# A change to a kernel

A Trainium2 kernel in raw Bass. Each change is traced through the code before it is run; then its result is given, and at the end why.

## The inputs

From the reference program:

~~~python
kernel_name = 'mk_perceiver_d2_seqx_r8_c82c2b'
~~~

The reference program's inputs, by name, type and shape:

~~~text
x: float32 [128, 32, 128]
ctx_768: float32 [128, 257, 96]
L0_xattn_Wq: float32 [128, 1024]
L0_xattn_Wk: float32 [96, 1024]
L0_xattn_Wv: float32 [96, 1024]
L0_xattn_Wo: float32 [1024, 128]
L0_xattn_bo: float32 [128]
L0_attn_Wq: float32 [128, 16, 64]
L0_attn_Wk: float32 [128, 16, 64]
L0_attn_Wv: float32 [128, 16, 64]
L0_attn_Wo: float32 [16, 64, 128]
L0_attn_proj: float32 [64, 64]
L0_attn_W1: float32 [128, 512]
L0_attn_b1: float32 [512]
L0_attn_W2: float32 [512, 128]
L0_attn_b2: float32 [128]
L0_attn_ln1_g: float32 [128]
L0_attn_ln1_b: float32 [128]
L0_attn_ln2_g: float32 [128]
L0_attn_ln2_b: float32 [128]
L0_ffn_gate_w: float32 [8, 128]
L0_ffn_w1: float32 [8, 128, 128]
L0_ffn_b1: float32 [8, 128]
L0_ffn_w2: float32 [8, 128, 128]
L0_ffn_b2: float32 [8, 128]
L0_ffn_w3: float32 [8, 128, 128]
L0_ffn_b3: float32 [8, 128]
L0_ffn_sw1: float32 [256, 128]
L0_ffn_sw2: float32 [256, 128]
L0_ffn_sw3: float32 [128, 256]
L1_xattn_q_w: float32 [128, 128]
L1_xattn_q_b: float32 [128]
L1_xattn_kv_w: float32 [96, 256]
L1_xattn_kv_b: float32 [256]
L1_xattn_proj_w: float32 [128, 128]
L1_xattn_proj_b: float32 [128]
L1_attn_Wq: float32 [128, 128]
L1_attn_Wk: float32 [128, 128]
L1_attn_Wv: float32 [128, 128]
L1_attn_Wo: float32 [128, 128]
L1_attn_bo: float32 [128]
L1_ffn_gate_w: float32 [32, 128]
L1_ffn_expert_gate: float32 [32, 64, 128]
L1_ffn_expert_up: float32 [32, 64, 128]
L1_ffn_expert_down: float32 [32, 128, 64]
L1_ffn_shared_gate_w: float32 [64, 128]
L1_ffn_shared_up_w: float32 [64, 128]
L1_ffn_shared_down_w: float32 [128, 64]
~~~

## The kernel

This version passes the check below. Parts that the changes do not touch are left out, as marked.

~~~python
from contextlib import ExitStack
import numpy as np
import concourse.bass as bass
from concourse import mybir
F32 = mybir.dt.float32
F32R = mybir.dt.float32r
ACT = mybir.ActivationFunctionType
ALU = mybir.AluOpType
AX = mybir.AxisListType
B, N, D = 128, 32, 128
P = 128
T = B * N // P
# ... lines 13 to 17 left out
NQ = 3
# ... lines 19 to 39 left out
class Core:
    def __init__(self, nc, ctx):
# ... lines 42 to 50 left out
        self.ident = sb("ident", [P, P])
        self.sems = []
        self.ps = ctx.enter_context(nc.psum_tensor("ps", [P, 8, 512], F32))
# ... lines 54 to 95 left out
def stage_xattn(nc, k, w, ctx_q, ctx_k, ctx_l, last_mask, scratch, next_loads, x_dram, ident):
    name = "l0"
    with ExitStack() as ctx:
# ... lines 99 to 105 left out
        ps = k.ps
# ... lines 107 to 128 left out
        S_B, T_B, A_B, O_B, X_AT = 0, 4, 6, 7, NQ * P
# ... lines 130 to 133 left out
        out_mm, x_ok, steps, last_ok = sem("out_mm"), sem("x_ok"), sem("steps"), sem("last_ok")
# ... lines 135 to 138 left out
        block = ctx.enter_context(nc.Block())
# ... lines 140 to 148 left out
        def _(sp):
# ... lines 150 to 162 left out
            sp.dma_start(k.ident[:, :], ident).then_inc(w_in, 16)
# ... lines 164 to 191 left out
        def _(pe):
            def turn_x(t):
                pe.wait_ge(xn_ok, t + 1)
                nc.tensor.transpose(ps[:, O_B, X_AT:X_AT + P], xn[:, :], k.ident[:, :]).then_inc(xt_mm, 1)
# ... lines 196 to 219 left out
            def make_chunks():
# ... lines 221 to 223 left out
                for h in range(H):
                    c, q, i, r = h // 2, 64 * (h % 2), h % HG, N * (h // HG)
                    for n in range(NQ):
                        bank = T_B + 2 * (i % 2) + n // 2
                        at_n = (2 * (n % 2) + i // 2) * D
                        last_i = nc.tensor.matmul(ps[r:r + N, bank, at_n:at_n + D], wvT[q:q + 64, c, N * n:N * n + N],
# ... lines 230 to 240 left out
            def sum_heads(n, j, t):
                if n == 0:
                    pe.wait_ge(o_sb, 4 * t + 5)
                    pe.wait_ge(x_ok, t + 1)
# ... lines 245 to 253 left out
            def turn_probs(t, b, has_query):
# ... lines 255 to 258 left out
                for kt in range(2):
                    for hg in range(HG):
                        last_i = nc.tensor.transpose(ps[:, T_B + kt, hg * P:hg * P + P],
                                                     probs[:, b, hg, kt * P:kt * P + P], k.ident[:, :])
                    last_i.then_inc(t_mm, 1)
            def weigh_ctx(v, b, j):
# ... lines 265 to 267 left out
                for c in range(NQ):
                    for kt in range(2):
                        at_k = (b * 2 + kt) * C + N * c
                        for hg in range(HG):
                            last_i = nc.tensor.matmul(ps[N * hg:N * hg + N, O_B, c * P:c * P + P],
# ... lines 273 to 330 left out
        def _(dve):
            def turned(t):
                dve.wait_ge(xt_mm, t + 1)
                nc.vector.tensor_copy(xnT[:, :], ps[:, O_B, X_AT:X_AT + P]).then_inc(xt_sb, 1)
            def moved(v, b, j):
                dve.wait_ge(o_mm, v + 1)
                nc.vector.tensor_copy(oT[:, j, :, b, :], ps[:, O_B, 0:NQ * P].rearrange("c (h n) -> c h n", n=N)
# ... lines 338 to 355 left out
            def residual(t):
                dve.wait_ge(out_mm, t + 1)
                add_to_x_and_count(nc, k, chain, t, ps[:, A_B, 0:D], bo[:, :]).then_inc(x_ok, 1)
# ... lines 359 to 388 left out
            dve.sem_inc(x_ok, 1)
# ... lines 390 to 468 left out
        def _(pool):
            def normal(u, b, j):
                pool.wait_ge(rd_ok, u + 1)
                pr = probs[:, b, :, 0:NK - 1]
                nc.gpsimd.tensor_tensor(pr, pr, rden[:, b, :, None].to_broadcast([P, HG, NK - 1]),
                                        ALU.mult).then_inc(norm_ok, 1)
                nc.gpsimd.tensor_tensor(last_p[:, j, HG * b:HG * b + HG], probs[:, b, :, NK - 1], rden[:, b, :],
                                        ALU.mult).then_inc(lp_ok, 1)
            def spread_last(t, j):
                pool.wait_ge(lt_ok, t + 1)
                nc.gpsimd.tensor_tensor(last_bd[:, j, :, :], last_pT[:, None, :].to_broadcast([P, SEQ, N]),
                                        last_m[:, :, None].to_broadcast([P, SEQ, N]), ALU.mult).then_inc(last_ok, 1)
            def tile(t, j, fills, first=False, x_after=True, last=False):
                for b in range(SEQ):
                    normal(4 * t + b, b, j)
                    if b == 0 and not first:
                        spread_last(t - 1, 1 - j)
            nc.gpsimd.memset(last_w[:, :, :], 0.0).then_inc(cleared, 1)
            pool.wait_ge(m_in, 16)
            pool.wait_ge(lp_set, 1)
            tiles(pool, tile)
            spread_last(T - 1, (T - 1) % 2)
def stage_heads(nc, k, w, ctx_t, ctx_l, last_mask, scratch, next_loads):
    name = "l1"
    with ExitStack() as ctx:
        sb = lambda n, s: ctx.enter_context(nc.sbuf_tensor(f"{name}_{n}", s, F32))
        sem = lambda n: k.sem(f"{name}_{n}")
        ps = k.ps
# ... lines 497 to 514 left out
            def _(sp):
                for dst, src in loads:
                    sp.dma_start(dst[:], src).then_inc(w_in, 16)
                sp.wait_ge(w_in, 16 * len(loads))
            @block.vector
            def _(dve):
                dve.wait_ge(w_in, 16 * len(loads))
                nc.vector.tensor_tensor(wohm[:, :, :], wo[:, None, :].to_broadcast([P, H, D]),
                                        hm[:, :, None].to_broadcast([P, H, D]), ALU.mult).then_inc(masked, 1)
                nc.vector.tensor_tensor(wom[:, :, :], wo[:, None, :].to_broadcast([P, HG, D]),
                                        hm4[:, :, None].to_broadcast([P, HG, D]), ALU.mult)
                nc.vector.tensor_scalar(qbs[:, :], qb[:, :], scale, None, ALU.mult)
            @block.tensor
            def _(pe):
                pe.wait_ge(w_in, 16 * len(loads))
                nc.tensor.matmul(ps[:, 0, 0:B], va[:, :], ctxl[:, :], start=True, stop=True).then_inc(made, 1)
                nc.tensor.matmul(ps[:, 1, 0:B], ka[:, :], ctxl[:, :], start=True, stop=True).then_inc(made, 1)
                pe.wait_ge(masked, 1)
                pe.wait_ge(v_ok, 1)
                for g in range(4):
                    nc.tensor.matmul(ps[:, 4 + g, :], vlast[:, :], wohm[:, HG * g:HG * g + HG, :],
                                     start=True, stop=True).then_inc(made, 1)
            @block.scalar
            def _(act):
                act.wait_ge(made, 1)
                nc.scalar.copy(vlast[:, :], ps[:, 0, 0:B]).then_inc(v_ok, 1)
                act.wait_ge(made, 2)
                nc.scalar.copy(klast[:, :], ps[:, 1, 0:B])
                for g in range(4):
                    act.wait_ge(made, 3 + g)
                    nc.scalar.copy(W[:, HG * g:HG * g + HG, :], ps[:, 4 + g, :].rearrange("p (c n) -> p c n", c=HG))
# ... lines 546 to 560 left out
        S_B, T_B, KV_B, O_B = 0, 4, 6, 7
        X_AT, Q_AT, OUT_AT = 0, P, 2 * P
# ... lines 563 to 567 left out
        lt_ok, last_ok, out_mm, x_ok = sem("lt_ok"), sem("last_ok"), sem("out_mm"), sem("x_ok")
# ... lines 569 to 571 left out
        block = ctx.enter_context(nc.Block())
# ... lines 573 to 581 left out
        def _(sp):
            def load(t, j):
                sp.dma_start(ctxT[0:C, j, :], ctx_t[bass.ds(t, 1), :, :].rearrange(
                    "t c n -> c (t n)")).then_inc(ctx_in[j], 16)
            load(0, 0)
            sp.dma_start(last_m[:, :], last_mask).then_inc(m_in, 16)
            sp.dma_start(scratch, W[:, :, :].rearrange("p h d -> p (h d)")).then_inc(w_out, 16)
            load(1, 1)
            sp.wait_ge(cleared, 1)
            sp.dma_start(last_w[SEQ * HG:SEQ * HG + 1, :, :], w["bo"]).then_inc(lw_in, 16)
            sp.wait_ge(w_out, 16)
            for h4 in range(HG):
                for b in range(SEQ):
                    row = N * h4 + HG * b
                    sp.dma_start(last_w[row:row + HG, :, :],
                                 scratch.rearrange("(t b) (g h d) -> b h g t d", b=SEQ, g=HG, h=HG)[b, h4]
                                 ).then_inc(lw_in, 16)
            for dst, src in next_loads:
                sp.dma_start(dst[:], src).then_inc(next_in, 16)
            with sp.Fori(1, T // 2) as i:
                for j in range(2):
                    sp.wait_ge(kv_mm, 4 * (2 * i + j) - 4)
                    load(2 * i + j, j)
            sp.wait_ge(next_in, 16 * len(next_loads))
        @block.tensor
        def _(pe):
            def turn_x(t):
                pe.wait_ge(xn_ok, t + 1)
                nc.tensor.transpose(ps[:, T_B, X_AT:X_AT + P], xn[:, :], k.ident[:, :]).then_inc(xt_mm, 1)
# ... lines 611 to 628 left out
            def turn_probs(v, b):
                pe.wait_ge(norm_ok, v + 1)
                for kt in range(2):
                    for hg in range(HG):
                        last_i = nc.tensor.transpose(ps[:, T_B + kt, hg * P:hg * P + P],
                                                     probs[:, b, hg, kt * P:kt * P + P], k.ident[:, :])
                    last_i.then_inc(t_mm, 1)
            def values(v, b, j, o_free=True):
                if o_free:
                    pe.wait_ge(o_sb, v)
                for kt in range(2):
                    for hg in range(HG):
                        at_v = V_AT + kt * P + N * hg
                        last_i = nc.tensor.matmul(ps[N * hg:N * hg + N, O_B, 0:P], kv[:, j, b, at_v:at_v + N],
# ... lines 643 to 654 left out
            def tile(t, j, fills, first=False, x_after=True, last=False):
                for b in range(SEQ):
# ... lines 657 to 681 left out
                    if b == 3 and not first:
                        pe.wait_ge(x_ok, t)
# ... lines 684 to 708 left out
        def _(dve):
# ... lines 710 to 724 left out
            def residual(t):
                dve.wait_ge(out_mm, t + 1)
                xt = at(k.x, t)
                nc.vector.tensor_tensor(xt, ps[:, T_B, OUT_AT:OUT_AT + D], xt, ALU.add).then_inc(x_ok, 1)
            def count(t):
                dve.wait_ge(x_ok, t + 1)
# ... lines 731 to 762 left out
        def _(act):
# ... lines 764 to 783 left out
            def store_o(v, b, j):
                act.wait_ge(o_mm, v + 1)
                nc.scalar.copy(oT[:, j, :, b, :], ps[:, O_B, 0:P].rearrange("p (h n) -> p h n", h=HG)).then_inc(o_sb, 1)
# ... lines 787 to 861 left out
def stage_performer(nc, k, bufs):
    dn = float(DH0) ** -0.25
    with ExitStack() as ctx:
        sb = lambda n, s: ctx.enter_context(nc.sbuf_tensor(f"enc_{n}", s, F32))
        ps = k.ps
# ... lines 867 to 870 left out
        with ExitStack() as att:
# ... lines 872 to 904 left out
            X_B, PAIRS = 6, (0, 4, 2)
# ... lines 906 to 925 left out
            def _(pe):
# ... lines 927 to 933 left out
                def turn_in(g):
# ... lines 935 to 937 left out
                    for n in range(4):
                        last = nc.tensor.transpose(ps[:, X_B + g % 2, n * P:n * P + P], xn4[:, g % 2, n, :], k.ident[:, :])
# ... lines 940 to 952 left out
                def largest_row():
                    pe.wait_ge(fin, 1)
                    nc.tensor.transpose(ps[0:1, X_B, 0:P], rowmax[:, :], k.ident[:, :]).then_inc(made, 1)
# ... lines 956 to 964 left out
                def turn(pair, src, sem):
                    for c in range(8):
                        last = nc.tensor.transpose(ps[:, pair + c // 4, (c % 4) * P:(c % 4) * P + P],
                                                   src[:, c * P:c * P + P], k.ident[:, :])
# ... lines 969 to 1188 left out
            def _(pool):
                def step(t, j, has):
                    if has(1):
                        if has(-1):
                            pool.wait_ge(v_mm, t)
                        nc.gpsimd.tensor_copy(xt[:, 1 - j, :, :], xs[:, bass.ds(t + 1, 1), :, :].rearrange(
                            "p t m q -> p (t m) q")).then_inc(xt_ok, 1)
                def halve(g):
                    pool.wait_ge(xf_ok, g + 1)
                    x4 = four(xf[:, g % 2, :])
                    nc.gpsimd.tensor_copy(group_of(0, g), x4).then_inc(xh_ok, 1)
                    pool.wait_ge(xh_ok, g + 1)
                    nc.gpsimd.tensor_tensor(group_of(1, g), x4, group_of(0, g).bitcast(F32), ALU.subtract).then_inc(xl_ok, 1)
                def halve_weights(n, w, src):
                    nc.gpsimd.tensor_copy(wide[:, 2 * w, :], src[:, :]).then_inc(halves, 1)
                    pool.wait_ge(halves, 2 * n + 1)
                    nc.gpsimd.tensor_tensor(wide[:, 2 * w + 1, :], src[:, :], wide[:, 2 * w, :].bitcast(F32),
                                            ALU.subtract).then_inc(halves, 1)
                for g in range(NG):
                    halve(g)
                    if 1 < g < 5:
                        halve_weights(g - 2, *((W_Q, bufs["wq"]), (W_K, bufs["wk"]), (W_V, bufs["wv"]))[g - 2])
                run(pool, step)
        with ExitStack() as net:
# ... lines 1213 to 1225 left out
            T_B, U_B, Y_B = 0, 2, 6
# ... lines 1227 to 1232 left out
            def _(pe):
                def turn(g, j):
                    pe.wait_ge(n_ok, PART * g + PART)
                    for n in range(PART):
                        last = nc.tensor.transpose(ps[:, T_B + j, n * P:n * P + P], n4[:, j, n, :], k.ident[:, :])
# ... lines 1238 to 1335 left out
            def _(act):
                rstd_act(nc, k, act, ln)
                def turned(g, j):
                    act.wait_ge(tr_mm, g + 1)
                    nc.scalar.copy(nT[:, j, :], ps[:, T_B + j, :]).then_inc(tr_ok, 1)
                def below(g, c):
                    if NF * g + c > 1:
                        act.wait_ge(m_ok, NF * g + c - 1)
                    act.wait_ge(up_mm, NF * g + c + 1)
                    nc.scalar.activation(low[:, c % 2, :], ps[:, U_B + c, :], ACT.Relu, bias=down_bias[:, c:c + 1],
                                         scale=-1.0).then_inc(low_ok, 1)
                def expo(g, c, reused):
                    act.wait_ge(low_ok, NF * g + c + 1)
                    if reused:
                        act.wait_ge(h_ok, NF * g + c - 1)
                    nc.scalar.activation(m[:, c % 2, :], low[:, c % 2, :], ACT.Exp, scale=-1.0).then_inc(m_ok, 1)
                def step(g, j, has):
                    if has(0):
                        for c in (0, 1):
                            below(g, c)
                        for c in (0, 1):
                            expo(g, c, has(-1))
                    if has(1):
                        turned(g + 1, 1 - j)
                    if has(0):
                        for c in (2, 3):
                            below(g, c)
                        for c in (2, 3):
                            expo(g, c, True)
                turned(0, 0)
                act.wait_ge(sum_ok, 3)
                groups(step)
            @block.gpsimd
            def _(pool):
                wide = [P, PART, D]
                def step(g, j, has):
                    if has(0):
                        pool.wait_ge(n_ok, PART * g + PART)
                        r, xs = part_of(res, g), part_of(k.x, g)
                        nc.gpsimd.tensor_tensor(r, n4[:, j, :, :], rows[:, 0:1, :].to_broadcast(wide),
                                                ALU.mult).then_inc(base_ok, 1)
                        pool.wait_ge(base_ok, 2 * g + 1)
                        pool.wait_ge(sum_ok, 5)
                        nc.gpsimd.tensor_tensor(r, r, row[:, None, :].to_broadcast(wide), ALU.add).then_inc(base_ok, 1)
                        nc.gpsimd.tensor_tensor(xs, xs, rows[:, 4:5, :].to_broadcast(wide), ALU.add)
                groups(step)
        with ExitStack() as end:
            sem = lambda n: k.sem(f"fin_{n}")
            PART = 4
            NG = T // PART
            n4 = end.enter_context(nc.sbuf_tensor("fin_n4", [P, 2, PART, D], F32))
# ... lines 1387 to 1392 stand in the diff
                act.wait_ge(sh_ok, 1)
                for g in range(NG):
                    if g > 1:
                        act.wait_ge(x_ok, g - 1)
                    for n in range(PART):
                        t = PART * g + n
                        last = nc.scalar.activation(n4[:, g % 2, n, :], res[:, t, :], ACT.Identity, bias=shift[:, t:t + 1],
                                                    scale=k.rstd[:, t:t + 1])
                    last.then_inc(n_ok, 1)
            @block.gpsimd
            def _(pool):
                for g in range(NG):
                    pool.wait_ge(n_ok, g + 1)
                    n = n4[:, g % 2, :, :]
                    nc.gpsimd.tensor_tensor(n, n, rows[:, 3:4, :].to_broadcast([P, PART, D]), ALU.mult).then_inc(g_ok, 1)
            @block.vector
            def _(dve):
                rstd_dve(nc, k, dve, ln, EPS_ENC)
                nc.vector.scalar_tensor_tensor(shift[:, :], k.mean[:, :], -1.0, k.rstd[:, :], ALU.mult,
                                               ALU.mult).then_inc(sh_ok, 1)
                for g in range(NG):
                    dve.wait_ge(g_ok, g + 1)
                    xs = k.x[:, PART * g:PART * g + PART, :]
                    nc.vector.tensor_tensor(xs, n4[:, g % 2, :, :], xs, ALU.add).then_inc(x_ok, 1)
                    dve.wait_ge(x_ok, g + 1)
# ... lines 1418 to 1423 stand in the diff
    nc.vector.tensor_tensor(gt, other, mine, ALU.is_gt)
    nc.vector.tensor_tensor(eq, other, mine, ALU.is_equal).then_inc(count, 1)
    dve.wait_ge(count, base + 1)
    nc.vector.tensor_tensor(eq, eq, lower[:, None, :, :].to_broadcast(shape), ALU.mult).then_inc(count, 1)
    dve.wait_ge(count, base + 2)
    nc.vector.tensor_tensor(gt, gt, eq, ALU.add).then_inc(count, 1)
    dve.wait_ge(count, base + 3)
    nc.vector.tensor_reduce(mask, gt, AX.X, ALU.add).then_inc(count, 1)
    dve.wait_ge(count, base + 4)
    nc.vector.tensor_scalar(mask, mask, float(keep), None, ALU.is_lt).then_inc(count, 1)
    dve.wait_ge(count, base + 5)
def router_logits(nc, k, ctx, name, gate, gate_in, n_experts, logits, sb, sem):
    xn, xnT = sb("xn_r", [P, 2, D]), sb("xnT_r", [P, 2, P])
    xn_ok, xt_mm, xt_sb, lg_mm = sem("xn_ok_r"), sem("xt_mm_r"), sem("xt_sb_r"), sem("lg_mm")
    ps = k.ps
    def tensor(pe):
        pe.sem_inc(xt_mm, 2)
        pe.sem_inc(lg_mm, 2)
        with pe.Fori(0, T // 2) as i:
            for j in range(2):
                pe.wait_ge(xn_ok, 2 * i + j + 1)
                nc.tensor.transpose(ps[:, j, 0:P], xn[:, j, :], k.ident[:, :]).then_inc(xt_mm, 1)
            for j in range(2):
                pe.wait_ge(xt_sb, 2 * i + j + 1)
                nc.tensor.matmul(logits[:, bass.ds((2 * i + j) * n_experts, n_experts)], xnT[:, j, :], gate,
                                 start=True, stop=True).then_inc(lg_mm, 1)
    def vector(dve):
        with dve.Fori(0, T // 2) as i:
            for j in range(2):
                dve.wait_ge(xt_mm, 2 * i + j + 1)
                normalise(nc, k, xn[:, j, :], 2 * i + j).then_inc(xn_ok, 1)
    def scalar(act):
        with act.Fori(0, T // 2) as i:
            for j in range(2):
                act.wait_ge(xt_mm, 2 * i + j + 3)
                act.wait_ge(lg_mm, 2 * i + j + 1)
                nc.scalar.copy(xnT[:, j, :], ps[:, j, 0:P]).then_inc(xt_sb, 1)
    return tensor, vector, scalar, lg_mm
def stage_moe0(nc, k, w):
    ED, NG, G4 = E0 * D, T // 4, 4 * E0
    with ExitStack() as ctx:
        sb = lambda n, s: ctx.enter_context(nc.sbuf_tensor(f"m0_{n}", s, F32))
        sbr = lambda n, s: ctx.enter_context(nc.sbuf_tensor(f"m0_{n}", s, F32R))
        sem = lambda n: k.sem(f"m0_{n}")
        ps = k.ps
# ... lines 1469 to 1491 left out
        (xt_ok, rt_ok, h1_mm, up_mm, x3_mm, h_ok, ht_mm, ht_ok, sa_ok, sh_ok, zo_mm, x_ok, g3_ok, x2_mm, pr_ok, half_ok,
         quarter_ok, y_ok, sum_ok) = [sem(n) for n in (
             "xt_ok rt_ok h1_mm up_mm x3_mm h_ok ht_mm ht_ok sa_ok sh_ok zo_mm x_ok g3_ok x2_mm pr_ok half_ok "
             "quarter_ok y_ok sum_ok").split()]
        H1, X3, HT, UP, ZO = 0, 2, 4, 6, 7
        X_B, L_B, R_B = 0, 2, 4
# ... lines 1498 to 1500 left out
        both = lambda pair: ps[:, pair:pair + 2, :].rearrange("p a b -> p (a b)")
# ... lines 1502 to 1506 left out
        block = ctx.enter_context(nc.Block())
# ... lines 1508 to 1516 left out
        def _(sp):
            sp.dma_start(gate[:, :], w["gate"]).then_inc(g_in, 16)
            sp.dma_start(lower[:, :, :], w["lower"]).then_inc(g_in, 16)
            for dst, src in loads:
                sp.dma_start(dst[:], src).then_inc(w_in, 16)
            sp.wait_ge(g_in, 32)
            sp.wait_ge(w_in, LOADED)
        @block.tensor
        def _(pe):
# ... lines 1526 to 1530 left out
                last.then_inc(lg_mm, 1)
            def wide_up(pair, n, j, s):
                for c in range(2):
                    out = ps[:, pair + c, :]
                    at_c = slice(512 * c, 512 * c + 512)
                    nc.tensor.matmul(out, rt[:, j, :], bias[:, 2 * n, at_c], start=True, stop=False)
                    nc.tensor.matmul(out, xt[:, j, 0, :], wide[:, 2 * n, at_c], start=False, stop=False)
                    nc.tensor.matmul(out, xt[:, j, 0, :], wide[:, 2 * n + 1, at_c], start=False, stop=False)
                    nc.tensor.matmul(out, xt[:, j, 1, :], wide[:, 2 * n, at_c], start=False, stop=True).then_inc(s, 1)
            def shared_up(t):
                for c in range(4):
                    last = nc.tensor.matmul(ps[:, UP, c * P:c * P + P], sw12[:, c * P:c * P + P], at(xf, t),
                                            start=True, stop=True)
                last.then_inc(up_mm, 1)
            def step(t, i, g, first=False, left=None):
                j, nxt = i % 2, left != 0
                if not first:
                    pe.wait_ge(pr_ok, t)
                pe.wait_ge(h_ok, t + 1)
                for e in range(E0):
                    last = nc.tensor.transpose(ps[:, HT + e // 4, (e % 4) * P:(e % 4) * P + P],
                                               z[:, e * P:e * P + P], k.ident[:, :])
                last.then_inc(ht_mm, 1)
                pe.wait_ge(sh_ok, t + 1)
                if not first:
                    pe.wait_ge(x_ok, t)
                for c in range(2):
                    last = nc.tensor.matmul(ps[:, ZO, 0:D], sh[:, c * P:c * P + P], sw3[:, c, :],
                                            start=c == 0, stop=c == 1)
                last.then_inc(zo_mm, 1)
                if nxt:
                    pe.wait_ge(xt_ok, t + 2)
                    pe.wait_ge(rt_ok, t + 2)
                    wide_up(H1, 0, 1 - j, h1_mm)
                    shared_up(t + 1)
                pe.wait_ge(ht_ok, t + 1)
                for c in range(2):
                    nc.tensor.matmul(ps[:, HT + c, :], ones[:, :], bias[:, 1, 512 * c:512 * c + 512], start=True, stop=False)
                    for e in range(4 * c, 4 * c + 4):
                        last = nc.tensor.matmul(ps[:, HT + c, (e % 4) * P:(e % 4) * P + P], hT[:, e * P:e * P + P],
                                                w2[:, e * D:e * D + D], start=False, stop=e % 4 == 3)
                last.then_inc(x2_mm, 1)
# ... lines 1573 to 1580 stand in the diff
                pe.wait_ge(xa_ok, g + 1)
                for n in range(4):
                    last = nc.tensor.transpose(ps[:, X_B + g % 2, n * P:n * P + P], xn4[:, g % 2, n, :], k.ident[:, :])
                last.then_inc(xt_mm, 1)
# ... lines 1585 to 1590 stand in the diff
                last = nc.tensor.transpose(ps[:, R_B + g // 4, (g % 4) * P:(g % 4) * P + P],
                                           rp[:, g, :, :].rearrange("p a b -> p (a b)"), k.ident[:, :])
                if g % 4 == 3:
                    last.then_inc(rp_mm, 1)
            pe.wait_ge(w_in, LOADED)
            pe.wait_ge(xf_ok, NG)
            pe.wait_ge(rp_ok, 2)
            shared_up(0)
            pe.wait_ge(wl_ok, 2)
            pe.wait_ge(bl_ok, 3)
            pe.wait_ge(ones_ok, 1)
            pe.wait_ge(xt_ok, 1)
            pe.wait_ge(rt_ok, 1)
            wide_up(H1, 0, 0, h1_mm)
            pe.wait_ge(gain_ok, 1)
            wide_up(X3, 1, 0, x3_mm)
            groups(pe, step)
        @block.scalar
        def _(act):
            def normal(g):
                if g > 1:
                    act.wait_ge(xt_mm, g - 1)
                for n in (2, 3):
                    t = 4 * g + n
                    last = nc.scalar.activation(xn4[:, g % 2, n, :], k.x[:, t, :], ACT.Identity, bias=shift[:, t:t + 1],
                                                scale=k.rstd[:, t:t + 1])
                last.then_inc(xa_ok, 1)
            def turned(g):
                act.wait_ge(xt_mm, g + 1)
                nc.scalar.copy(xf[:, 4 * g:4 * g + 4, :], four(X_B + g % 2)).then_inc(xf_ok, 1)
            def silus(t):
                act.wait_ge(up_mm, t + 1)
                nc.scalar.activation(sa[:, :], ps[:, UP, 0:2 * P], ACT.Silu).then_inc(sa_ok, 1)
                for e in range(E0):
                    if e % 4 == 0:
                        act.wait_ge(h1_mm, 2 * t + e // 4 + 1)
                    last = nc.scalar.activation(z[:, e * P:e * P + P], ps[:, H1 + e // 4, (e % 4) * P:(e % 4) * P + P],
                                                ACT.Silu, scale=at(score, t)[:, e:e + 1])
                last.then_inc(h_ok, 1)
            def step(t, i, g, first=False, left=None):
                act.wait_ge(ht_mm, t + 1)
                nc.scalar.copy(hT[:, :], both(HT)).then_inc(ht_ok, 1)
# ... lines 1633 to 1655 left out
        def _(dve):
# ... lines 1657 to 1698 left out
            def step(t, i, g, first=False, left=None):
# ... lines 1700 to 1703 left out
                nc.vector.tensor_tensor(at(k.x, t), ps[:, ZO, 0:D], at(k.x, t), ALU.add).then_inc(x_ok, 1)
# ... lines 1705 to 1775 left out
        def _(pool):
# ... lines 1777 to 1785 left out
            def summed(t):
# ... lines 1787 to 1793 left out
                pool.wait_ge(x_ok, t + 1)
# ... lines 1795 to 1833 left out
def stage_alibi(nc, k, bufs, moe, next_loads):
    with ExitStack() as ctx:
        sb = lambda n, s: ctx.enter_context(nc.sbuf_tensor(f"al_{n}", s, F32))
        sem = lambda n: k.sem(f"al_{n}")
        ps = k.ps
# ... lines 1839 to 1853 left out
        (ln, set_ok, xn_ok, xt_mm, xt_sb, kq_mm, kq_ok, v_mm, v_ok, kbd_ok, bo_ok, s_mm, mx_ok, sub_ok, exp_ok, pt_ok,
         o_mm, rec_ok, o_ok, at_mm, at_ok, wo_mm, x_ok) = [sem(n) for n in (
             "ln set_ok xn_ok xt_mm xt_sb kq_mm kq_ok v_mm v_ok kbd_ok bo_ok s_mm mx_ok sub_ok exp_ok pt_ok "
             "o_mm rec_ok o_ok at_mm at_ok wo_mm x_ok").split()]
        S_B, KQ_B, V_B, O_B, X_B = 0, 4, 5, 6, 7
# ... lines 1859 to 1861 left out
        block = ctx.enter_context(nc.Block())
# ... lines 1863 to 1874 left out
            for t in range(T - 4, T + 1):
                step(t, t % 2, within(t))
        def part(n):
            return n // 2, slice(HALF * (n % 2), HALF * (n % 2) + HALF)
        @block.sync
        def _(sp):
            for dst, src in next_loads:
                sp.dma_start(dst[:], src).then_inc(next_in, 16)
            sp.wait_ge(next_in, 16 * len(next_loads))
        @block.tensor
        def _(pe):
            def scores(t):
                pe.wait_ge(sub_ok, t + 1)
                pe.nop(nofuse=True)
                for hg in range(HG):
                    r = N * hg
                    for b in range(SEQ):
                        nc.tensor.matmul(ps[N * b:N * b + N, S_B + hg, 0:HG * N], k.ident[r:r + N, r:r + N],
                                         alibi[r:r + N, HG * hg:HG * hg + HG, :], start=True, stop=False)
                pe.wait_ge(kbd_ok, t + 1)
                pe.nop(nofuse=True)
                for hg in range(HG):
                    r = N * hg
                    for b in range(SEQ):
                        last = nc.tensor.matmul(ps[N * b:N * b + N, S_B + hg, 0:HG * N], kq[r:r + N, 1, N * b:N * b + N],
                                                kbd[r:r + N, b, :, :], start=False, stop=True)
                last.then_inc(s_mm, 1)
            def keys_queries(t, j):
                pe.wait_ge(xt_sb, t + 1)
                nc.tensor.matmul(ps[:, KQ_B, 0:P], wk[:, :], xnT[:, j, :], start=True, stop=True)
                nc.tensor.matmul(ps[:, KQ_B, P:2 * P], wqs[:, :], xnT[:, j, :], start=True, stop=True).then_inc(kq_mm, 1)
            def value(t, j):
                pe.wait_ge(v_ok, t + 1)
                nc.tensor.matmul(ps[:, V_B, 0:P], xnT[:, j, :], wv[:, :], start=True, stop=True).then_inc(v_mm, 1)
            def values(t, j):
                pe.wait_ge(pt_ok, t + 1)
                pe.wait_ge(v_ok, t + 2)
                pe.nop(nofuse=True)
                for h in range(H):
                    for b in range(SEQ):
                        r = N * b
                        last = nc.tensor.matmul(ps[r:r + N, O_B, DA * h:DA * h + DA], pT[r:r + N, j, h, :],
# ... lines 1917 to 1922 stand in the diff
                    pe.wait_ge(o_ok, t)
                    pe.wait_ge(x_ok, t)
                    nc.tensor.transpose(ps[:, X_B, A_AT:A_AT + P], o[:, :, :].rearrange("p h d -> p (h d)"),
                                        k.ident[:, :]).then_inc(at_mm, 1)
                if has(3):
                    pe.wait_ge(xn_ok, t + 4)
# ... lines 1929 to 1934 stand in the diff
                    if has(3):
                        pe.wait_ge(xt_sb, t + 4)
                    nc.tensor.matmul(ps[:, X_B, W_AT:W_AT + D], aT[:, :], wo[:, :], start=True, stop=True).then_inc(wo_mm, 1)
                if has(0):
                    values(t, j)
            pe.wait_ge(set_ok, 3)
            run(pe, step)
        @block.scalar
        def _(act):
            def normal(t):
                nc.scalar.activation(xn[:, :], at(k.x, t), ACT.Identity, bias=shift[:, bass.ds(t, 1)],
                                     scale=k.rstd[:, bass.ds(t, 1)]).then_inc(xn_ok, 1)
            def step(t, j, has):
                if has(3):
                    act.wait_ge(xt_mm, t + 4)
                if has(-1):
                    act.wait_ge(at_mm, t)
                    nc.scalar.copy(aT[:, :], ps[:, X_B, A_AT:A_AT + P]).then_inc(at_ok, 1)
                if has(3):
                    nc.scalar.copy(xnT[:, 1 - j, :], ps[:, X_B, 0:P]).then_inc(xt_sb, 1)
                if has(1):
                    act.wait_ge(v_mm, t + 2)
                    nc.scalar.copy(va[:, 1 - j, :, 0:DH1],
                                   ps[:, V_B, 0:P].rearrange("p (h d) -> p h d", h=H)).then_inc(v_ok, 1)
                if has(2):
                    act.wait_ge(kq_mm, t + 3)
                    nc.scalar.copy(kq[:, :, :], ps[:, KQ_B, 0:2 * P].rearrange("p (a q) -> p a q", a=2)).then_inc(kq_ok, 1)
                if has(1):
                    act.wait_ge(sub_ok, t + 3)
                    nc.scalar.activation(e[:, :, :], e[:, :, :], ACT.Exp).then_inc(exp_ok, 1)
                if has(4):
                    normal(t + 4)
                if not has(4) and has(0):
                    m, cols = part(t + 4 - T)
                    if t == T - 4:
                        act.wait_ge(next_in, 16 * len(next_loads))
                    nc.scalar.copy(wide[:, 2 * m, cols], raw[m][:, cols]).then_inc(wh_ok, 1)
            act.sem_inc(v_ok, 1)
            rstd_act(nc, k, act, ln)
            act.wait_ge(set_ok, 3)
            normal(0)
            run(act, step)
        @block.vector
        def _(dve):
# ... lines 1979 to 1991 left out
            def residual(t):
# ... lines 1993 to 1995 left out
                nc.vector.tensor_tensor(xt, ps[:, X_B, W_AT:W_AT + D], xt, ALU.add).then_inc(x_ok, 1)
# ... lines 1997 to 2000 left out
            def count(t):
                dve.wait_ge(x_ok, t + 2)
                nc.vector.nop(nofuse=True)
                nc.vector.bn_stats(at(k.stats, t), at(k.x, t))
            def divide(t):
                dve.wait_ge(o_mm, t + 1)
                src = ps[:, O_B, 0:H * DA].rearrange("p (h d) -> p h d", h=H)
# ... lines 2008 to 2023 left out
            dve.sem_inc(x_ok, 1)
            run(dve, step)
        @block.gpsimd
        def _(pool):
            def step(t, j, has):
                if has(2):
                    pool.wait_ge(kq_ok, t + 3)
                    shape = [P, SEQ, HG, N]
                    nc.gpsimd.tensor_tensor(kbd[:, :, :, :], kq[:, 0, :].rearrange("p (b n) -> p b n", b=SEQ)[
                        :, :, None, :].to_broadcast(shape), hm4[:, None, :, None].to_broadcast(shape),
                        ALU.mult).then_inc(kbd_ok, 1)
                    xt = at(k.x, t + 2)
                    nc.gpsimd.tensor_tensor(xt, xt, bo[:, :], ALU.add).then_inc(bo_ok, 1)
                if not has(4) and has(0):
                    m, cols = part(t + 4 - T)
                    pool.wait_ge(wh_ok, t + 5 - T)
                    nc.gpsimd.tensor_tensor(wide[:, 2 * m + 1, cols], raw[m][:, cols], wide[:, 2 * m, cols].bitcast(F32),
                                            ALU.subtract)
            run(pool, step)
def stage_moe1(nc, k, bufs):
    UNITS, START = [8, 8, 6, 6, 5], [0, 8, 16, 22, 28]
    NU, NX, NG = len(UNITS), E1 + 1, 8
# ... lines 2046 to 2048 left out
    with ExitStack() as ctx:
# ... lines 2050 to 2052 left out
        ps = k.ps
# ... lines 2054 to 2067 left out
        (xt_ok, gu_mm, sg_ok, hh_raw, hh_ok, tr_mm, tr_ok, dn_mm, cb_ok, x_ok) = [sem(n) for n in (
            "xt_ok gu_mm sg_ok hh_raw hh_ok tr_mm tr_ok dn_mm cb_ok x_ok").split()]
        G_B, T_B, ACC = 0, 4, 6
        X_B, L_B = 0, 2
# ... lines 2072 to 2074 left out
        block = ctx.enter_context(nc.Block())
        @block.tensor
        def _(pe):
# ... lines 2078 to 2080 left out
                    t = 4 * g + n
                    at_t = (t % 16) * E1
                    last = nc.tensor.matmul(ps[:, L_B + t // 16, at_t:at_t + E1], xf4[:, g % 2, n, :], gate[:, :],
                                            start=True, stop=True)
                last.then_inc(lg_mm, 1)
            def gates(g, j):
                n, c = UNITS[g] * I1, START[g] * I1
                b = G_B + 2 * ((NU * j + g) % 2)
                for half in range(2):
                    last = product(nc, ps[:, b + half, 0:n], [xt[:, j, m, :] for m in range(2)],
                                   [wide[:, 2 * half + m, c:c + n] for m in range(2)])
                last.then_inc(gu_mm, 1)
            def chunks(g):
                return [(c, min(P, (UNITS[g] - 2 * c) * I1)) for c in range((UNITS[g] + 1) // 2)]
            def turn_h(g, j, v):
                par = (NU * j + g) % 2
                pe.wait_ge(hh_ok, v + 1)
                for c, n in chunks(g):
                    if n < P:
                        nc.tensor.nop(nofuse=True)
                    last = nc.tensor.transpose(ps[0:n, T_B + par, c * P:c * P + P], hh[:, par, c * P:c * P + n],
                                               k.ident[:, :])
                last.then_inc(tr_mm, 1)
            def down(g, j, v):
                par = (NU * j + g) % 2
                pe.wait_ge(tr_ok, v + 1)
                for c, n in chunks(g):
                    last = nc.tensor.matmul(ps[:, ACC, 0:D], hT[0:n, par, c * P:c * P + P], wd[0:n, START[g] // 2 + c, :],
                                            start=g == 0 and c == 0, stop=n < P)
                last.then_inc(dn_mm, 1)
            def tile(t, j, first=False, last=False):
                for g in range(NU):
                    v = NU * t + g
                    if g < NU - 1:
                        gates(g + 1, j)
                    elif not last:
                        pe.wait_ge(xt_ok, t + 2)
                        gates(0, 1 - j)
                    if g > 0:
                        if g == 1 and not first:
                            pe.wait_ge(x_ok, t)
                        down(g - 1, j, v - 1)
# ... lines 2123 to 2129 stand in the diff
                pe.wait_ge(xa_ok, g + 1)
                for n in range(4):
                    last = nc.tensor.transpose(ps[:, X_B + g % 2, n * P:n * P + P], xn4[:, g % 2, n, :], k.ident[:, :])
                last.then_inc(xt_mm, 1)
                if g:
                    route(g - 1)
            route(NG - 1)
            pe.wait_ge(xt_ok, 1)
            pe.wait_ge(xf_ok, NG)
            gates(0, 0)
            pe.wait_ge(sg_sc, 2)
            tile(0, 0, first=True)
            with pe.Fori(0, T // 2 - 1) as i:
                tile(2 * i + 1, 1)
                tile(2 * i + 2, 0)
            tile(T - 1, 1, last=True)
            down(NU - 1, 1, NU * T - 1)
        @block.scalar
        def _(act):
            def normal(g):
                if g > 1:
                    act.wait_ge(xt_mm, g - 1)
                for n in (2, 3):
                    t = 4 * g + n
                    last = nc.scalar.activation(xn4[:, g % 2, n, :], k.x[:, t, :], ACT.Identity, bias=shift[:, t:t + 1],
                                                scale=k.rstd[:, t:t + 1])
                last.then_inc(xa_ok, 1)
            def turned(g):
                act.wait_ge(xt_mm, g + 1)
                if g > 1:
                    act.wait_ge(xl_ok, g - 1)
                    act.wait_ge(lg_mm, g - 1)
                nc.scalar.copy(xf4[:, g % 2, :, :], four(X_B + g % 2)).then_inc(xf_ok, 1)
            def sigmoids(half):
                act.wait_ge(lg_mm, 4 * half + 4)
                nc.scalar.activation(sc[:, 16 * half:16 * half + 16, :].rearrange("p t e -> p (t e)"), logits[:, half, :],
                                     ACT.Sigmoid).then_inc(sg_sc, 1)
            def silu(g, j, v):
                par, n = (NU * j + g) % 2, UNITS[g] * I1
                act.wait_ge(gu_mm, v + 1)
                nc.scalar.activation(sg[:, par, 0:n], ps[:, G_B + 2 * par, 0:n], ACT.Silu).then_inc(sg_ok, 1)
            def moved(g, j, v):
# ... lines 2172 to 2201 left out
        def _(dve):
# ... lines 2203 to 2305 left out
            def out(t):
                dve.wait_ge(dn_mm, NU * t + NU)
                nc.vector.tensor_tensor(at(k.x, t), ps[:, ACC, 0:D], at(k.x, t), ALU.add).then_inc(x_ok, 1)
# ... lines 2309 to 2360 left out
        def _(pool):
            def high(g):
                pool.wait_ge(xf_ok, g + 1)
                nc.gpsimd.tensor_copy(group(0, g), xf4[:, g % 2, :, :]).then_inc(xh_ok, 1)
            def tile_in(t, j):
                nc.gpsimd.tensor_copy(xt[:, j, :, :], xs[:, bass.ds(t, 1), :, :].rearrange(
                    "p t m q -> p (t m) q")).then_inc(xt_ok, 1)
            def weigh(g, j, v):
                par, n = (NU * j + g) % 2, UNITS[g]
                pool.wait_ge(hh_raw, v + 1)
                h = hh[:, par, 0:n * I1].rearrange("p (e i) -> p e i", e=n)
                nc.gpsimd.tensor_tensor(h, h, comb_t[:, j, START[g]:START[g] + n, None].to_broadcast([P, n, I1]),
                                        ALU.mult).then_inc(hh_ok, 1)
            def tile(t, j, first=False, last=False):
                for g in range(NU):
                    weigh(g, j, NU * t + g)
                    if g == 1 and not last:
                        if not first:
                            pool.wait_ge(gu_mm, NU * t)
                        tile_in(t + 1, 1 - j)
            for g in range(NG):
                high(g)
            pool.wait_ge(xl_ok, NG)
            tile_in(0, 0)
            tile(0, 0, first=True)
            with pool.Fori(0, T // 2 - 1) as i:
                tile(2 * i + 1, 1)
                tile(2 * i + 2, 0)
            tile(T - 1, 1, last=True)
# ... lines 2390 to 2392 left out
        block = ctx.enter_context(nc.Block())
        @block.sync
        def _(sp):
            sp.dma_start(out_dram.rearrange("(t p) d -> p t d", p=P), k.x[:, :, :]).then_inc(stored, 16)
            sp.wait_ge(stored, 16)
def program(nc, d, out, scratch):
    with ExitStack() as ctx:
        k = Core(nc, ctx)
        with ExitStack() as layer0:
            enc, enc_loads = performer_weights(nc, layer0, {n[2:]: a for n, a in d.items() if n.startswith("e_")})
            stage_xattn(nc, k, {n[3:]: a for n, a in d.items() if n.startswith("a0_")},
                        d["ctx_q"], d["ctx_k"], d["ctx_l"], d["last_mask"], scratch, enc_loads, d["x"], d["ident"])
# ... lines 2405 to 2415 left out
def layout(v):
# ... lines 2417 to 2428 left out
    d = {"x": x, "ident": np.eye(P, dtype=f), "ctx_t": ctx_t, "ctx_q": ctx_q, "ctx_k": ctx_k, "ctx_l": ctx_l,
# ... lines 2430 to 2478 left out
    both = lambda e, sh: np.concatenate([np.asarray(v[e]).reshape(E1 * I1, D), np.asarray(v[sh])]).T
# ... lines 2480 to 2499 left out
~~~

## The check

Each version is built for the chip and then run in the instruction-level simulator with its race detector on. The run must end, and the outputs must be finite and agree with the reference within bounds. A version can fail by a data race, a semaphore race, a deadlock, NaN or inf, wrong values, a read of memory that it has not written, or a refusal by the build. The simulator fills memory that was never written with NaN and refuses most reads of bytes that still belong to an earlier tile. The race detector takes semaphore waits and drains, with what follows from them, as order. Queue order serves between TensorE's matmuls and transposes, except in the row-tile case below; on another engine it does not order a compute instruction's write after an earlier compute instruction's read, whatever the distance. It also counts as data races, when nothing orders them, two engines on one PSUM bank and 32-partition quadrant, reads included; two matmuls from different row tiles of one tiling mode into one bank and quadrant; and two Pool instructions in which different Q7 cores both read or both write the same 16 partitions, the cores being counted from each operand's start partition. A wait on an engine's compute instruction covers its earlier compute instructions. Most reads of SBUF or PSUM bytes last written under another tensor's name are refused, padding included.

## Change 1, to the kernel above

~~~diff
--- before.py
+++ after.py
@@ -1387,6 +1387,10 @@
             shift = end.enter_context(nc.sbuf_tensor("fin_shift", [P, T], F32))
             ln, sh_ok, n_ok, g_ok, x_ok = sem("ln"), sem("sh_ok"), sem("n_ok"), sem("g_ok"), sem("x_ok")
             block = end.enter_context(nc.Block())
+            @block.tensor
+            def _(pe):
+                pe.wait_ge(x_ok, NG - 1)
+                keep_clock(nc, k, 7, 8)
             @block.scalar
             def _(act):
                 rstd_act(nc, k, act, ln)
@@ -1418,6 +1422,9 @@
                     for n in range(PART):
                         t = PART * g + n
                         nc.vector.bn_stats(k.stats[:, t, :], k.x[:, t, :])
+def keep_clock(nc, k, bank, n):
+    for _ in range(n):
+        nc.tensor.matmul(k.ps[:, bank, 0:P], k.ident[:, :], k.ident[:, :], start=True, stop=True)
 def ranked_mask(nc, dve, count, s, gt, eq, lower, mask, n, keep, base):
     shape = [P, T, n, n]
     mine, other = s[:, :, :, None].to_broadcast(shape), s[:, :, None, :].to_broadcast(shape)
@@ -1573,8 +1580,10 @@
                 if nxt:
                     pe.wait_ge(g3_ok, t + 1)
                     wide_up(X3, 1, 1 - j, x3_mm)
+            keep_clock(nc, k, 7, 8)
             pe.wait_ge(g_in, 32)
             for g in range(NG):
+                keep_clock(nc, k, 7, 1)
                 if g > 1:
                     pe.wait_ge(xf_ok, g - 1)
                 pe.wait_ge(xv_ok, g + 1)
@@ -1585,6 +1594,7 @@
                 if g:
                     route(g - 1)
             route(NG - 1)
+            keep_clock(nc, k, 7, 40)
             pe.wait_ge(st, 10)
             pe.wait_ge(zero_ok, 1)
             for g in range(NG):
@@ -1917,6 +1927,8 @@
                                                 va[r:r + N, j, h, :], start=True, stop=True)
                 last.then_inc(o_mm, 1)
             def step(t, j, has):
+                if has(-1):
+                    keep_clock(nc, k, V_B, 1)
                 if has(1):
                     scores(t + 1)
                 if has(-1):
@@ -1929,6 +1941,9 @@
                     nc.tensor.transpose(ps[:, X_B, 0:P], xn[:, :], k.ident[:, :]).then_inc(xt_mm, 1)
                 if has(2):
                     keys_queries(t + 2, j)
+                if has(-1):
+                    keep_clock(nc, k, O_B, 1)
+                if has(2):
                     value(t + 2, j)
                 if has(-1):
                     pe.wait_ge(at_ok, t)
@@ -2123,7 +2138,9 @@
                     elif not first:
                         down(NU - 1, 1 - j, v - 1)
                     turn_h(g, j, v)
+            keep_clock(nc, k, 7, 8)
             for g in range(NG):
+                keep_clock(nc, k, 7, 1)
                 if g > 1:
                     pe.wait_ge(xf_ok, g - 1)
                 pe.wait_ge(xv_ok, g + 1)
~~~

### Trace

1. Hunks in the diff's order.
 - End block of `stage_performer`: a new TensorE program that waits `x_ok` at NG - 1 and runs `keep_clock(nc, k, 7, 8)`, touching bank 7 and `k.ident`.
 - New helper `keep_clock`: n matmuls of `k.ident` by `k.ident` into `k.ps[:, bank, 0:P]`, start and stop both set, no increment.
 - `stage_moe0`: 8 matmuls before `pe.wait_ge(g_in, 32)`, one per group g, then 40 after `route(NG - 1)`, all into bank 7.
 - `stage_alibi`, start of `step`: one matmul into `V_B` (bank 5) when `has(-1)`.
 - `stage_alibi`, after `keys_queries`: one matmul into `O_B` (bank 6) when `has(-1)`. The `has(2)` body is split, so `value` follows that matmul.
 - `stage_moe1`: 8 matmuls before the group loop and one per group, into bank 7.

2. Helper operands. `k.ident` is `[P, P]` F32 in SBUF, filled by `sp.dma_start(k.ident[:, :], ident).then_inc(w_in, 16)` in the first stage and already used by every transpose. The output is 128 partitions by 128 fp32, 512 bytes in one 2 KiB bank, in PSUM. That is legal for TensorE. The product is the identity matrix, finite, and `start=True` makes it overwrite rather than add. The name `ps` is the same tensor for all stages.

3. End block. `NG = T // PART` = 32 / 4 = 8, so the wait is for 7. `nc.vector.tensor_tensor(xs, n4[:, g % 2, :, :], xs, ALU.add).then_inc(x_ok, 1)` runs eight times, so 7 is reached. No wait in the block's programs depends on TensorE, since its matmuls increment nothing. The printed programs of this block read SBUF only, so bank 7 has no rival within it. The previous user is `Y_B = 6` in the block before. The lines that open that block are left out, so order across that block edge rests on lines not printed.

4. `stage_moe0`. Could bank 7 collide with routing? Routing uses `X_B, L_B, R_B = 0, 2, 4`: `X_B + g % 2` gives 0 and 1, and `R_B + g // 4` gives 4 and 5. Bank 7 is `ZO`. Its printed reader is `ps[:, ZO, 0:D]` in the DVE `step`, for results that follow `zo_mm`; TensorE issues those matmuls after the 40 clock matmuls, and the first of each pair has `start=c == 0`, which overwrites. The Trainium skill's PSUM page says matmuls start and complete in program order, so the identity cannot land later. Closed for the printed accesses.

5. `stage_moe1`. `G_B, T_B, ACC = 0, 4, 6`: gates use banks 0 to 3, `T_B + par` gives 4 and 5, and `ACC` is 6. `X_B, L_B = 0, 2` add 0 to 3. Bank 7 is idle in the printed code. Closed within the stage.

6. `stage_alibi`, `O_B`. Does the identity destroy `values(t - 1)` before DVE reads it? `values(t - 1)` is issued at the end of step t - 1 with `o_mm`. DVE's `divide` waits `o_mm` and reads `ps[:, O_B, 0:H * DA]`. Before the new matmul in step t, TensorE passes `pe.wait_ge(o_ok, t)` under the same `has(-1)`. At t = 1 that is `o_ok` 1, the result of tile 0. The rest of `divide` is left out, but `o` is produced from that bank, and the count is the one TensorE already uses to read `o`. The data of tile t - 1 has therefore been consumed.
 Next on this bank is `values(t, j)`, in 32-row tiles with `start=True`. The clock matmul uses the full 128 rows, so it is not of the same tiling mode as the 32-row ones. Program order puts the real products last. `down` in `stage_moe1` likewise mixes 128-row and shorter operands into `ACC`, which shows a mixed case only from partition 0. A small doubt about a reported race remains here.

7. `stage_alibi`, `V_B`. Who holds bank 5 at the start of step t? `value(t + 2, j)` in step t writes `ps[:, V_B, 0:P]` and increments `v_mm`. Step t - 1 therefore wrote the values of tile t + 1 there.
 ScalarE reads tile t + 1 in its own step t: `act.wait_ge(v_mm, t + 2)`, then `nc.scalar.copy(va[:, 1 - j, :, 0:DH1], ps[:, V_B, 0:P]...).then_inc(v_ok, 1)`.
 Count check: `act.sem_inc(v_ok, 1)` seeds 1, so the copy of tile n brings `v_ok` to n + 2. `value(t + 2)` waits `v_ok` at t + 3, the copy of tile t + 1. That wait protects the real overwrite. The new matmul stands before it, at the top of the step.

8. Trip by hand at t = 1, the first step with a tile t - 1.
 - TensorE step 0: `value(2)` waits `v_ok` 3 (copy of tile 1), then writes tile 2's values to bank 5, giving `v_mm` 3. `values(0)` waits `v_ok` 2 only.
 - TensorE step 1: `keep_clock(nc, k, V_B, 1)` comes with no wait in front. It overwrites columns 0 to 127 of bank 5, exactly tile 2's values, with the identity.
 - ScalarE step 1 copies tile 2 after `v_mm` 3.
 Is this a race or an ordered overwrite? Before that copy, ScalarE passes `act.wait_ge(at_mm, t)` under `has(-1)`, here `at_mm` 1. That increment is on the transpose of `o` in TensorE step 1, issued after the clock matmul. A wait on an engine's compute instruction covers its earlier compute instructions, and TensorE completes matmuls in program order. The copy therefore always comes after the identity has landed: ordered, with no bank conflict.

9. Was the earlier read of bank 5, the copy of tile 1, finished before the clock matmul? `value(2)` in step 0 already waited `v_ok` 3, which is that copy. Closed, so no race on that side either.

10. Middle trip, t = 10: step 9 writes tile 11's values, step 10 overwrites them, ScalarE waits `at_mm` 10 and copies the identity to `va`. End: at t = T - 2 = 30 tile 31 is lost in the same way. At t = 31 and t = 32 `has(1)` fails, and nothing pending remains in the bank.
 So tiles 2 to 31 attend over identity rows in place of their values. Everything stays finite, and the result passes through `o`, `aT` and `wo` into `k.x`. No wait changes its count, so nothing hangs.

11. The split of `has(2)`: `value` still precedes `pe.wait_ge(at_ok, t)`, and ScalarE's `v_ok` for tile t + 1 depends on `at_mm`, issued earlier. No cycle arises.

12. Weighing. The certain fault is the `V_B` matmul, which replaces live values before ScalarE's copy on every schedule, with the order fixed by `at_mm`. The possible lesser faults are a reported row-tile race on `O_B` and unseen block edges for bank 7. The forecast is finite but wrong outputs.

Verdict before the run: it gives wrong values (chance of passing: 4 in 100).

### Result

The version failed with a data race.

~~~text
PsumBankConflict: PSUM bank conflict (core 0): PE WRITE(ps) and the earlier Activation READ(ps) both use PSUM bank 5, partitions 0-31, and nothing orders them: the earlier instruction is Activation instruction #2610 and engine PE is only synchronized with Activation instructions through #2609.
Prior Instruction I-10507 : ACT TensorCopy wait:S[al_v_mm]>=32 out=[dt.float32@al_va_set+144:[[288, 128], [9, 16], [1, 8]]] in=[dt.float32@ps_set+2560:[[4096, 128], [1, 128]]]  update:S[al_v_ok]++1
Current Instruction I-10291 :  PE Matmult out=[dt.float32@ps_set+2560:[[4096, 128], [1, 128]]] in=[dt.float32@ident_set:[[128, 128], [1, 128]], dt.float32@ident_set:[[128, 128], [1, 128]]] start_tensor_calc=True stop_tensor_calc=True tile_size=(128, 128) tile_position=(0, 0) 
~~~

## Trying a fix

TensorE writes bank 5 while ScalarE's copy, waiting `al_v_mm` at 32, is not ordered before it. `act.wait_ge(v_mm, t + 2)` gives t = 30, the copy of tile 31. Up to step 30, step t - 1 waits `v_ok` at t + 2 in `value(t + 1, j)`. In step 30 `has(2)` fails, and `values(30)` waits only 32, the copy of tile 30; that of tile 31 makes 33. The `V_B` line at the top of step 31 is therefore unguarded. Steps 7 and 8 hold: it also destroys live values earlier. Step 10 missed the pending read. A repair needs a bank both read and dead. After `scores(t + 1)`, that is `KQ_B`: `kbd_ok` t + 2 follows the `kq` copy of tile t + 1, and `keys_queries(t + 2, j)` comes later. A `v_ok` wait at the top would leave the lost values.

~~~diff
--- before.py
+++ after.py
@@ -1928,9 +1928,8 @@
                 last.then_inc(o_mm, 1)
             def step(t, j, has):
-                if has(-1):
-                    keep_clock(nc, k, V_B, 1)
                 if has(1):
                     scores(t + 1)
                 if has(-1):
+                    keep_clock(nc, k, KQ_B, 1)
                     pe.wait_ge(o_ok, t)
                     pe.wait_ge(x_ok, t)
~~~

Bank 5 again sees only `value`. For bank 4, Pool's `kbd_ok` follows `kq_ok`, so each clock matmul comes after ScalarE's last read; in steps 31 and 32 the wait for 32 passed in step 30 still covers it. No count changes, so no deadlock arises. The `O_B` matmul ran through step 30 without a report. A left-out reader of bank 4, or a fault in `stage_moe1`, is the remaining risk, and a modest one. Chance of passing: 88 in 100.

The patched version passed the check.

The run confirms that both faults on the `V_B` line are gone: no race on bank 5, and outputs within bounds. The patch cures them; it was not run on a chip. It keeps a clock matmul in every step that had the `V_B` one, but gives up its place ahead of the `sub_ok` and `kbd_ok` waits in `scores(t + 1)`. That no left-out line reads bank 4 was a guess, and the run reported no such conflict. Where `has(2)` holds, `V_B` would also serve between the `v_ok` wait and matmul of `value`.

## Why change 1 failed

The rule that two engines on one bank and quadrant must be ordered is in the check's text. The Trainium skill's PSUM page makes it a chip hazard too: overlap raises `PSUM_COLLISION` and colliding reads mostly get wrong data. The overlap on a chip was not run. Before the change `value` was the only printed writer of bank 5 in this stage, and its own `v_ok` wait guarded it.

For the lost values the rule is that a matmul with `start=True` replaces what its output elements hold, so those elements have to be dead, and the bank free of the other engines' accesses. It also clears the written-bits of the whole bank in the quadrants it writes, so no accumulation group may be open there.

The trace in hindsight. Step 10 went wrong: "At t = 31 and t = 32 `has(1)` fails, and nothing pending remains in the bank." It considered new copies and skipped the one that ScalarE starts in step 30, which may still be running when TensorE enters step 31. Step 9 had closed the read side at t = 1 through `value(2)`, and that closure was carried to the last trips without checking that a `value` call exists there. The guard `if has(2):` shows the gap. Step 12 took the error over: its list of possible faults lacks the race on bank 5, so the verdict named wrong values where the run stopped at a race.

Steps 7 and 8 named a separate fault on the same line. The recount upholds it, but no run reported it; the race stopped the first version before its outputs were compared. Step 6's row-tile doubt about `O_B` was not borne out: the clock matmul there stands in the patched version, which passed.

To carry over. When a PSUM write is added to a pipelined loop, check its wait against the previous reader in the drain steps too, where a guard such as `has(2)` drops the call that carried the wait.
